# A change to a kernel

A Trainium2 kernel in raw Bass. Each change is traced through the code before it is run; then its result is given, and at the end why.

## The inputs

From the reference program:

~~~python
kernel_name = 'mk_adj_preln_d2_adj_512_f18b28'
~~~

The reference program's inputs, by name, type and shape:

~~~text
x: float32 [64, 256, 512]
adj: bool [64, 256, 256]
L0_gnn_Wq: float32 [512, 256]
L0_gnn_Wk: float32 [512, 256]
L0_gnn_Wv: float32 [512, 256]
L0_gnn_Wo: float32 [256, 512]
L0_gnn_bo: float32 [512]
L1_gnn_map_w: float32 [512, 512]
L1_gnn_map_b: float32 [512]
L1_gnn_q_w: float32 [512, 512]
L1_gnn_q_b: float32 [512]
L1_gnn_k_w: float32 [512, 512]
L1_gnn_k_b: float32 [512]
L1_gnn_gcn_map_w: float32 [512, 512]
L1_gnn_gcn_map_b: float32 [512]
L1_gnn_gcn_W: float32 [64, 64]
~~~

## The kernel

This version passes the check below. Parts that the changes do not touch are left out, as marked.

~~~python
from contextlib import ExitStack
import numpy as np
import concourse.bass as bass
from concourse import mybir
F32 = mybir.dt.float32
F32R = mybir.dt.float32r
U8 = mybir.dt.uint8
ALU = mybir.AluOpType
ACT = mybir.ActivationFunctionType
PASSES = ((0, 0), (0, 1), (1, 0))
LN_EPS = 1e-5
COS_EPS = 1e-8
# ... lines 13 to 19 stand in the diff
    DH = 64
    INNER = wq.shape[1]
    H0, H1 = INNER // DH, D // DH
# ... lines 23 to 45 stand in the diff
    with ctx:
        def sb(name, shape, dt=F32):
            return ctx.enter_context(nc.sbuf_tensor(name, shape, dt))
        w_qkv = sb("w_qkv", [128, 2, 3, KT, INNER], F32R)
        w_o = sb("w_o", [128, 2, PAIRS0, D], F32R)
        w_map = sb("w_map", [128, 2, KT, D], F32R)
        w_q = sb("w_q", [128, 2, KT, D], F32R)
        w_k = sb("w_k", [128, 2, KT, D], F32R)
        w_v = sb("w_v", [128, 2, KT, D], F32R)
        bias_o = sb("bias_o", [128, D])
        bias_v = sb("bias_v", [128, D])
        bias_m = sb("bias_m", [128, KT])
        bias_q = sb("bias_q", [128, KT])
        bias_k = sb("bias_k", [128, KT])
# ... lines 60 to 63 left out
        gcn_w = sb("gcn_w", [128, DH])
        gcn_b = sb("gcn_b", [128, H1 // 2])
        x_in = sb("x_in", [128, C, D])
        x_mid = sb("x_mid", [128, C, D])
# ... lines 68 to 73 stand in the diff
        ptm = sb("ptm", [128, H0, C * N])
        m32 = ptm[:, 0:2, :].rearrange("p a (b n) -> p (a b) n", n=N)
# ... lines 76 to 83 stand in the diff
        oT1 = sb("oT1", [128, N])
# ... lines 85 to 90 stand in the diff
        mask1 = sb("mask1", [128, C, N])
        keep = sb("keep", [128, C, 2])
# ... lines 93 to 108 left out
        bank = [ctx.enter_context(nc.psum_tensor(f"bank{b}", [128, 512], F32)) for b in range(8)]
        score_bank, gram_bank, t_bank = bank[0:2], bank[2:4], bank[0:2]
        v_bank = gram_bank
        def count(name):
            return ctx.enter_context(nc.semaphore(name))
        passed_sync, passed_gpsimd, passed_vector = count("passed_sync"), count("passed_gpsimd"), count("passed_vector")
        stage_in = [count(f"stage_in{k}") for k in range(4)]
        stage_hi = count("stage_hi")
        stage_lo = count("stage_lo")
        small_in = count("small_in")
        gcn_in = count("gcn_in")
        made = count("made")
        pick_made = count("pick_made")
        fold_full = count("fold_full")
# ... lines 123 to 128 stand in the diff
        stored = count("stored")
        product_full = count("product_full")
# ... lines 131 to 136 stand in the diff
        mask0_ready = count("mask0_ready")
        mid_ready = count("mid_ready")
# ... lines 139 to 148 left out
        score_full = count("score_full")
# ... lines 150 to 156 left out
        oT1_ready = count("oT1_ready")
        o_full = count("o_full")
# ... lines 159 to 166 stand in the diff
            body(G - 1, None, False)
        def steps(order, a, n, more):
            return [s for s in order if (isinstance(s, tuple) and a is not None)
                    or (isinstance(s, str) and n is not None and (more or s not in ("x", "adj", "stats0", "rstd0", "norm0")))]
        def flat(ap):
            return ap.rearrange("p a b -> p (a b)")
        def halves(w, dst):
            v = w.rearrange("(k p) n -> p k n", p=128)
            return [(v[:, 2 * i:2 * i + 2, :], [dst[:, s, 2 * i:2 * i + 2, :] for s in range(2)]) for i in range(KT // 2)]
# ... lines 176 to 190 stand in the diff
            with nc.allow_non_contiguous_dma("small biases, once"):
                sp.dma_start(x_in[:, :, :], x[0].rearrange("(c p) d -> p c d", p=128)).then_inc(x_loaded, 16)
                sp.dma_start(adj8[:, :, :], adj[0].rearrange("(c p) j -> p c j", p=128)).then_inc(adj_loaded, 16)
                for k, (src, _) in enumerate(PIECES):
                    if EARLIER[k]:
                        sp.wait_ge(stage_lo, EARLIER[k][-1] + 1)
                        sp.sem_inc(passed_sync, 1)
                    if k == 3:
# ... lines 199 to 204 stand in the diff
                    if kind == "x":
                        sp.wait_ge(h_ready, 4 * n + 2)
                        sp.sem_inc(passed_sync, 1)
# ... lines 208 to 213 stand in the diff
                        sp.dma_start(out[a].rearrange("(c p) d -> p c d", p=128), x_res[:, :, :]).then_inc(stored, 16)
                    elif kind == "move":
                        sp.wait_ge(product_done, out_of_psum(n, "wo1"))
                        sp.sem_inc(passed_sync, 1)
                        if a is not None:
# ... lines 219 to 225 stand in the diff
                        sp.wait_ge(keep_ready, n + 1)
                        sp.sem_inc(passed_sync, 1)
                        sp.dma_start(adj8[:, :, :], adj[n + 1].rearrange("(c p) j -> p c j", p=128)).then_inc(adj_loaded, 16)
# ... lines 229 to 232 left out
        def _(pool):
# ... lines 234 to 245 left out
            for r in range(2):
                pool.wait_ge(made, 7 + r)
                rows = pick_f[32 * r:32 * r + 8, :, :].rearrange("p t (e d) -> p t e d", d=DH)
# ... lines 249 to 261 left out
            with nc.allow_non_contiguous_dma("small biases, once"):
# ... lines 263 to 265 left out
                for half in range(2):
                    part = slice(64 * half, 64 * half + 64)
# ... lines 268 to 271 left out
            def body(a, n, more):
                for s in steps(POOL, a, n, more):
# ... lines 274 to 295 left out
                    elif kind == "back":
# ... lines 297 to 299 left out
                        part = x_res[:, :, 128 * p:128 * p + 128]
                        g.tensor_tensor(part, part, rel[:, :, :], ALU.add).then_inc(res_added, 1)
                    elif kind[:3] == "sum":
                        hd = int(kind[3])
                        pool.wait_ge(rsum0_done, H0 * n + hd + 1)
                        pool.sem_inc(passed_gpsimd, 1)
                        for c in range(C):
                            last = g.tensor_scalar(prob0[:, hd, c, :], prob0[:, hd, c, :], rsum0[:, hd, c:c + 1], 0.0, ALU.mult, ALU.add)
                        last.then_inc(prob0_done, 1)
                    elif kind == "rstd1":
# ... lines 310 to 316 stand in the diff
                            pool.wait_ge(masked, pairs(a, PAIRS1, 4))
                            pool.wait_ge(fac_steps, pairs(a, PAIRS1, 3))
                            pool.sem_inc(passed_gpsimd, 1)
                        g.tensor_scalar(mask1[:, :, :], adj8[:, :, :], MASKED_L1, 0.0, ALU.mult, ALU.add).then_inc(mask1_ready, 1)
                        for c in range(C):
                            first = adj8[:, c, 0:2]
# ... lines 323 to 332 left out
        def _(act):
            s_ = nc.scalar
            def split_high(k):
                act.wait_ge(stage_in[SLOT[k]], 16 * len(EARLIER[k]) + 16)
# ... lines 337 to 342 stand in the diff
            def body(a, n, more):
                for s in steps(SCALAR, a, n, more):
                    kind, p = s if isinstance(s, tuple) else (s, None)
# ... lines 346 to 354 stand in the diff
                            act.wait_ge(masked, pairs(a, p, 4) + 2 * e + c + 1)
                            e_sl = att[:, p % 2, e, c, :]
# ... lines 357 to 363 left out
                    elif kind == "value":
                        act.wait_ge(uv_full, pairs(a, p) + 1)
                        act.wait_ge(o_full, pairs(a, p))
                        s_.activation(oT1[:, :], v_bank[0][:, 0:N], ACT.Copy).then_inc(oT1_ready, 1)
# ... lines 368 to 374 stand in the diff
                        s_.activation(qkm[:, 0, 2 * w + t, :], bank[bank_of[kind]][:, 0:N], ACT.Copy).then_inc(high_done, 1)
                    elif kind == "av":
                        act.wait_ge(product_full, in_psum(n, kind))
                        s_.activation(flat(oT0[:, 0, :, :]), bank[bank_of[kind]][:, :], ACT.Copy).then_inc(high_done, 1)
                    elif kind in ("exp0", "exp1", "exp2", "exp3"):
                        hd = int(kind[3])
# ... lines 381 to 385 left out
                    elif kind[:2] == "pt":
                        if kind == "pt0":
# ... lines 388 to 408 stand in the diff
            dve.sem_inc(rel_done, PAIRS1)
            def row_stats(src, c):
# ... lines 411 to 427 left out
            def split_low(k):
                high, low = PIECES[k][1]
                dve.wait_ge(stage_hi, k + 1)
# ... lines 431 to 436 stand in the diff
                    if a is None and kind in SPLIT_LOW:
                        split_low(SPLIT_LOW[kind])
                    if a is None and kind == "s0":
# ... lines 440 to 455 stand in the diff
                            if kind == "s0":
                                dve.wait_ge(mask0_ready, n + 1)
# ... lines 458 to 492 left out
                    elif kind == "back":
# ... lines 494 to 496 left out
                        v_.scalar_tensor_tensor(rel[:, :, :].rearrange("p c (e d) -> p (c e) d", d=DH),
                                                v_bank[1][:, 0:N].rearrange("p (x d) -> p x d", d=DH), 0.0,
                                                fac1[:, p, :, :].rearrange("p c (e o) -> p (c e) o", o=1).to_broadcast([128, 2 * C, DH]),
# ... lines 500 to 506 stand in the diff
                        v_.tensor_tensor(qkm[:, 1, 2 * w + t, :], full[:, 0:N], qkm[:, 0, 2 * w + t, :].bitcast(F32), ALU.subtract).then_inc(product_done, 1)
                    elif kind == "v0":
                        v_.tensor_copy(flat(v0[:, :, :]), full[:, :]).then_inc(product_done, 1)
                    elif kind in ("s0", "s1", "s2", "s3"):
                        hd = int(kind[1])
# ... lines 512 to 516 left out
                    elif kind[:3] == "sum":
                        hd = int(kind[3])
# ... lines 519 to 522 left out
                    elif kind in ("wo0", "wo1"):
                        c = int(kind[2])
                        dve.wait_ge(mid_ready, 2 * n + c + 1)
                        v_.tensor_tensor(x_mid[:, c, :], full[:, :], x_mid[:, c, :], ALU.add).then_inc(product_done, 1)
                        dve.wait_ge(product_done, out_of_psum(n, kind))
# ... lines 528 to 538 stand in the diff
                        normalise(2 * n + 2, x_in)
                    elif kind == "stats0":
                        dve.wait_ge(x_loaded, 16 * n + 32)
# ... lines 542 to 556 stand in the diff
                        v_.tensor_copy(rnT[0:H1, :], full[0:H1, 0:N]).then_inc(rt_high, 1)
                        dve.wait_ge(rt_high, n + 1)
                        v_.tensor_tensor(rnT[32:32 + H1, :], full[0:H1, 0:N], rnT[0:H1, :].bitcast(F32), ALU.subtract).then_inc(product_done, 1)
# ... lines 560 to 566 stand in the diff
            pe.wait_ge(made, 9)
            pe.sem_inc(score_full, PAIRS1)
            pe.sem_inc(gram_full, PAIRS1)
# ... lines 570 to 599 stand in the diff
                        b = 2 * outer + c
                        last = t_.transpose(dst[:, b * 128:b * 128 + 128], src_of(outer, c), ident[:, :])
                return last
            def project(dst, w, t, rhs, chunks=range(KT)):
                for k in chunks:
                    for i, (ws, rs) in enumerate(PASSES):
                        last = t_.matmul(dst, w(ws, k)[:, t * 128:t * 128 + 128], rhs[:, rs, k, :],
                                         start=(k == 0 and i == 0), stop=(k == KT - 1 and i == 2))
                return last
            def project_rows(dst, lhs, chunks, c, w):
                for k in range(chunks):
                    for i, (ls, ws) in enumerate(PASSES):
                        last = t_.matmul(dst, lhs[:, ls, k, c * 128:c * 128 + 128], w(ws, k),
                                         start=(k == 0 and i == 0), stop=(k == chunks - 1 and i == 2))
                return last
            def head_products(banks, left, right):
                last = [None, None]
                for c in range(C):
                    for i, (ls, rs) in enumerate(PASSES):
                        for e in range(2):
                            r = slice(64 * e, 64 * e + 64)
                            last[e] = t_.matmul(banks[e][:, c * N:c * N + N], left[r, ls, c * 128:c * 128 + 128], right[r, rs, :],
                                                start=(i == 0), stop=(i == 2))
                return last
# ... lines 624 to 629 left out
            def body(a, n, more):
# ... lines 631 to 648 stand in the diff
                        head_products(gram_bank, nrm[:, :, p, :], nrm[:, :, p, :])[1].then_inc(gram_full, 1)
                    elif kind in ("turn_a", "turn_b"):
                        e = "ab".index(kind[5])
                        pe.wait_ge(gated, pairs(a, p, 4) + 2 * e + 2)
                        transposes(t_bank[e], lambda jc, c: att[:, p % 2, e, c, jc * 128:jc * 128 + 128]).then_inc(t_full, 1)
# ... lines 654 to 660 stand in the diff
                        for c in range(C):
                            last = t_.transpose(v_bank[1][:, c * 128:c * 128 + 128], oT1[:, c * 128:c * 128 + 128], ident[:, :])
                        last.then_inc(o_full, 1)
# ... lines 664 to 742 stand in the diff
           L1_gnn_q_b, L1_gnn_k_w, L1_gnn_k_b, L1_gnn_gcn_map_w, L1_gnn_gcn_map_b, L1_gnn_gcn_W):
    import concourse.bacc as bacc
    from concourse.bass_utils import run_bass_kernel_spmd
    def rows(a):
        return np.ascontiguousarray(a)
# ... lines 748 to 754 stand in the diff
        "gcn_t": rows(np.asarray(L1_gnn_gcn_W).T),
# ... lines 756 to 762 left out
~~~

## The check

Each version is built for the chip and then run in the instruction-level simulator with its race detector on. The run must end, and the outputs must be finite and agree with the reference within bounds. A version can fail by a data race, a semaphore race, a deadlock, NaN or inf, wrong values, a read of memory that it has not written, or a refusal by the build. The simulator fills memory that was never written with NaN and refuses most reads of bytes that still belong to an earlier tile.

## Change 1, to the kernel above

~~~diff
--- before.py
+++ after.py
@@ -13,7 +13,7 @@
 COS_THRESHOLD = 0.1
 MASKED_L1 = -1e10
 FLT_MAX = float(np.finfo(np.float32).max)
-def gnn_two_layers(nc, x, adj, wq, wk, wv, wo, bo, map_t, map_b, q_t, q_b, k_t, k_b, gcn_map, gcn_map_b, gcn_t, out):
+def gnn_two_layers(nc, x, adj, wq, wk, wv, wo, bo, map_t, map_rows, map_b, q_t, q_b, k_t, k_b, gcn_map, gcn_map_b, gcn_t, out):
     G, N, D = x.shape
     C = N // 128
     KT = D // 128
@@ -23,23 +23,34 @@
     PAIRS0, PAIRS1 = H0 // 2, H1 // 2
     SCALE = DH ** -0.5
     assert (C, KT, H0, H1) == (2, 4, 4, 8)
-    TENSOR = ["ht0a", "ht0b", "qk0", "qk1", ("score", 0), ("cos", 0), "qk2", "s0", "s1", "qk3", "v0", ("turn_a", 0), ("turn_b", 0), "s2", "s3", ("value", 0), "pt0", "pt1", ("back", 0), ("score", 1), ("cos", 1), "pt2", "pt3", "av", ("turn_a", 1), ("turn_b", 1), "wo0", ("value", 1), "wo1", ("back", 1), ("score", 2), ("cos", 2), "ht1a", "ht1b", "m0", ("turn_a", 2), ("turn_b", 2), "m1", ("value", 2), "m2", ("back", 2), ("score", 3), ("cos", 3), "m3", "ss", "q0", ("turn_a", 3), ("turn_b", 3), "k0", "rt", "q1", ("value", 3), "vv0", ("back", 3), "k1", "bc0", "bc1", "vv1", "q2", "k2", "q3", "k3"]
-    SCALAR = ["ht0a", "ht0b", ("unit", 0), ("unit", 1), "qk0", "qk1", ("exp_a", 0), ("exp_b", 0), "qk2", "qk3", "exp0", "exp1", ("turn_a", 0), ("turn_b", 0), "exp2", "exp3", ("value", 0), "pt0", "pt1", ("exp_a", 1), ("exp_b", 1), "pt2", "pt3", "av", ("turn_a", 1), ("turn_b", 1), ("value", 1), ("exp_a", 2), ("exp_b", 2), "ht1a", "ht1b", "m0", ("turn_a", 2), ("turn_b", 2), "m1", ("value", 2), "m2", ("exp_a", 3), ("exp_b", 3), "m3", "q0", ("turn_a", 3), ("turn_b", 3), "k0", "q1", ("value", 3), "k1", "q2", "k2", "q3", "k3"]
-    VECTOR = ["ht0a", "ht0b", "qk0", "qk1", ("score_a", 0), ("score_b", 0), "qk2", "s0", "s1", ("cos_a", 0), ("cos_b", 0), ("factor", 0), "qk3", "sum0", "v0", "s2", "s3", "sum1", "sum2", "sum3", ("back", 0), ("score_a", 1), ("score_b", 1), ("cos_a", 1), ("cos_b", 1), ("factor", 1), "av", "wo0", "wo1", "norm1", ("back", 1), ("score_a", 2), ("score_b", 2), "ht1a", "ht1b", ("cos_a", 2), ("cos_b", 2), ("factor", 2), "stats0", "m0", "m1", "m2", ("back", 2), ("score_a", 3), ("score_b", 3), "norm0", "m3", ("cos_a", 3), ("cos_b", 3), ("factor", 3), "ss", "q0", "k0", "rt", "q1", "vv0", ("back", 3), "k1", "bc0", "bc1", "vv1", "q2", "k2", "q3", "k3"]
+    TENSOR = [("q", 0), ("k", 0), "ht0a", "ht0b", "qk0", "qk1", ("score", 0), ("cos", 0), ("q", 1), ("k", 1), ("vv", 0), ("vv", 1), "qk2", "s0", "s1", "qk3", "v0", ("turn_a", 0), ("turn_b", 0), "s2", "s3", ("value", 0), "pt0", "pt1", ("back", 0), ("score", 1), ("cos", 1), ("q", 2), ("k", 2), "pt2", "pt3", "av", ("turn_a", 1), ("turn_b", 1), "wo0", ("value", 1), "wo1", ("back", 1), ("score", 2), ("cos", 2), ("q", 3), ("k", 3), "ht1a", "ht1b", "m0", ("turn_a", 2), ("turn_b", 2), "m1", ("value", 2), "m2", ("back", 2), ("score", 3), ("cos", 3), "m3", "ss", ("turn_a", 3), ("turn_b", 3), "rt", ("value", 3), ("back", 3), "bc0", "bc1"]
+    SCALAR = [("q", 0), ("k", 0), "ht0a", "ht0b", ("unit", 0), ("unit", 1), "qk0", "qk1", ("exp_a", 0), ("exp_b", 0), ("q", 1), ("k", 1), "qk2", "qk3", "exp0", "exp1", ("turn_a", 0), ("turn_b", 0), "exp2", "exp3", ("value", 0), "pt0", "pt1", ("exp_a", 1), ("exp_b", 1), ("q", 2), ("k", 2), "pt2", "pt3", "av", ("turn_a", 1), ("turn_b", 1), ("value", 1), ("exp_a", 2), ("exp_b", 2), ("q", 3), ("k", 3), "ht1a", "ht1b", "m0", ("turn_a", 2), ("turn_b", 2), "m1", ("value", 2), "m2", ("exp_a", 3), ("exp_b", 3), "m3", ("turn_a", 3), ("turn_b", 3), ("value", 3)]
+    VECTOR = [("q", 0), ("k", 0), "ht0a", "ht0b", "qk0", "qk1", ("score_a", 0), ("score_b", 0), "qk2", "s0", "s1", ("cos_a", 0), ("cos_b", 0), ("factor", 0), ("q", 1), ("k", 1), ("vv", 0), ("vv", 1), "qk3", "sum0", "v0", "s2", "s3", "sum1", "sum2", "sum3", ("back", 0), ("score_a", 1), ("score_b", 1), ("cos_a", 1), ("cos_b", 1), ("factor", 1), ("q", 2), ("k", 2), "av", "wo0", "wo1", "norm1", ("back", 1), ("score_a", 2), ("score_b", 2), "ht1a", "ht1b", ("cos_a", 2), ("cos_b", 2), ("factor", 2), ("q", 3), ("k", 3), "stats0", ("back", 2), ("score_a", 3), ("score_b", 3), "norm0", ("cos_a", 3), ("cos_b", 3), ("factor", 3), "ss", "rt", ("back", 3), "bc0", "bc1"]
     POOL = [("unit", 0), ("unit", 1), "mask0", "mid", "sum0", "sum1", "sum2", "sum3", ("back", 0), "rstd1", ("back", 1), "m0", "m1", "m2", "rstd0", ("back", 2), "m3", "pow", ("back", 3), "mask1"]
     PBANKS = 4
     SYNC = ["x", ("out", 0), "move", "adj"]
-    PRODUCTS = [s for s in TENSOR if isinstance(s, str)]
+    PRODUCTS = [s for s in TENSOR if isinstance(s, str) or s[0] in ("q", "k", "vv")]
+    OWN = [s for s in PRODUCTS if isinstance(s, str)]
+    LATER = [s for s in PRODUCTS if isinstance(s, tuple)]
     bank_of = {s: 4 + k % PBANKS for k, s in enumerate(PRODUCTS)}
-    TURNED = [s for s in PRODUCTS if s[:2] == "pt"]
-    BY_VECTOR = [s for s in VECTOR if s in PRODUCTS]
-    HIGHS = [s for s in SCALAR if s[:2] in ("ht", "qk", "av") or (isinstance(s, str) and s[0] in "mqk" and s[1].isdigit())]
+    TURNED = [s for s in OWN if s[:2] == "pt"]
+    MAPPED = [s for s in OWN if s in ("m0", "m1", "m2", "m3")]
+    BY_VECTOR = [s for s in VECTOR if s in OWN]
+    LATER_BY_VECTOR = [s for s in VECTOR if s in LATER]
+    HIGHS = [s for s in SCALAR if s[:2] in ("ht", "qk", "av")]
+    LATER_HIGHS = [s for s in SCALAR if s in LATER]
     def in_psum(n, name):
-        return len(PRODUCTS) * n + PRODUCTS.index(name) + 1
+        return len(OWN) * n + OWN.index(name) + 1
     def out_of_psum(n, name):
         return len(BY_VECTOR) * (n + 1) + BY_VECTOR.index(name) + 1
     def high_of(n, name):
         return len(HIGHS) * n + HIGHS.index(name) + 1
+    def later_in_psum(a, step):
+        return len(LATER) * a + LATER.index(step) + 1
+    def later_out_of_psum(a, step):
+        return len(LATER_BY_VECTOR) * (a + 1) + LATER_BY_VECTOR.index(step) + 1
+    def later_high_of(a, step):
+        return len(LATER_HIGHS) * a + LATER_HIGHS.index(step) + 1
     def pairs(a, p, steps=1):
         return steps * PAIRS1 * (a + 1) + steps * p
     ctx = ExitStack()
@@ -68,6 +79,7 @@
         x_res = sb("x_res", [128, C, D])
         h = sb("h", [128, C, D])
         hT = sb("hT", [128, 2, KT, N], F32R)
+        gT = sb("gT", [128, 2, KT, N], F32R)
         qkm = sb("qkm", [128, 2, KT, N], F32R)
         v0 = sb("v0", [128, C, INNER])
         prob0 = sb("prob0", [128, H0, C, N])
@@ -76,8 +88,8 @@
         msq = ptm[:, 2:4, :].rearrange("p a (b n) -> p (a b) n", n=N)
         oT0 = sb("oT0", [128, 2, PAIRS0, N], F32R)
         nrm = sb("nrm", [128, 2, KT, N], F32R)
-        q1 = sb("q1", [128, 2, KT, N], F32R)
-        k1 = sb("k1", [128, 2, KT, N], F32R)
+        q1 = sb("q1", [128, 2, 2, N], F32R)
+        k1 = sb("k1", [128, 2, 2, N], F32R)
         v1 = sb("v1", [128, C, D])
         att = sb("att", [128, 2, 2, C, N])
         uT = sb("uT", [128, 2, C * N])
@@ -85,6 +97,7 @@
         pick_f = uT[:, 0, :].rearrange("p (t m) -> p t m", m=128)
         gcn_bb = v1[:, 0, :].rearrange("p (h m) -> p h m", m=128)
         gcn_rows = att[:, :, :, :, :].rearrange("p a b c n -> p (a b c n)").rearrange("p (h d) -> p h d", d=D)
+        map_raw = att[:, :, :, :, :].rearrange("p a b c n -> p (a b c n)").rearrange("p (h d) -> p h d", d=D)
         rel = sb("rel", [128, C, 128])
         adj8 = sb("adj8", [128, C, N], U8)
         mask0 = sb("mask0", [128, C, N])
@@ -123,6 +136,9 @@
         fold_half = count("fold_half")
         fold_hi = count("fold_hi")
         fold_done = count("fold_done")
+        map_raw_in = count("map_raw_in")
+        q_raw_in = count("q_raw_in")
+        k_raw_in = count("k_raw_in")
         x_loaded = count("x_loaded")
         adj_loaded = count("adj_loaded")
         res_moved = count("res_moved")
@@ -131,6 +147,10 @@
         product_done = count("product_done")
         high_done = count("high_done")
         pT_ready = count("pT_ready")
+        m_ready = count("m_ready")
+        later_full = count("later_full")
+        later_done = count("later_done")
+        later_high = count("later_high")
         stat_done = count("stat_done")
         var_done = count("var_done")
         h_ready = count("h_ready")
@@ -159,8 +179,10 @@
         fac_steps = count("fac_steps")
         rel_done = count("rel_done")
         res_added = count("res_added")
-        def rounds(eng, body):
+        def rounds(eng, body, join=None):
             body(None, 0, True)
+            if join is not None:
+                join()
             with nc.Fori(0, G - 2, engines=[eng.engine], hint_back_edge=True) as a:
                 body(a, a + 1, True)
             body(G - 2, G - 1, False)
@@ -176,15 +198,30 @@
         PIECES = [(w.rearrange("(k p) n -> p k n", p=128), [w_qkv[:, s, i, :, :] for s in range(2)])
                   for i, w in enumerate((wq, wk, wv))]
         PIECES += [(wo.rearrange("(k p) n -> p k n", p=128), [w_o[:, s, :, :] for s in range(2)])]
-        PIECES += halves(map_t, w_map) + halves(q_t, w_q) + halves(k_t, w_k)
+        PIECES += halves(map_t, w_map)
         slots = [flat(t[:, :, :]) for t in (x_mid, x_res, v1, uT)]
-        SLOT = [0, 1, 2, 3, 0, 1, 3, 1, 3, 1]
+        SLOT = [0, 1, 2, 3, 0, 1]
+        q_raw = [slots[k].rearrange("p (k d) -> p k d", d=D) for k in (1, 3)]
+        k_raw = [slots[k].rearrange("p (k d) -> p k d", d=D) for k in (2, 1)]
+        by_rows = lambda w: w.rearrange("(k p) n -> p k n", p=128)
         EARLIER = [[j for j in range(k) if SLOT[j] == SLOT[k]] for k in range(len(PIECES))]
-        SPLIT_HIGH = {"qk0": 4, "qk2": 5, "exp0": 6, "exp1": 7, "pt0": 8, "pt2": 9}
-        SPLIT_LOW = {"qk1": 4, "qk3": 5, "sum0": 6, "sum1": 7, "av": 8, "wo0": 9}
-        FOLD = {"s2": 0, "pt0": 1, "av": 2, "wo0": 3, "ht1a": 4}
-        FOLD_HIGH = {"exp3": 0, "pt1": 1, "av": 2, "ht1a": 3}
-        FOLD_LOW = {"sum3": 0, "av": 1, "wo0": 2, "ht1a": 3, "ht1b": 4}
+        def at(order, names, first):
+            return {s: first + i for i, s in enumerate(s for s in order if s in names)}
+        SPLIT_HIGH = at(SCALAR, ("qk0", "qk2"), 4)
+        SPLIT_LOW = at(VECTOR, ("qk1", "qk3"), 4)
+        BIAS_V, BIAS_Q, BIAS_K = 4, 5, 10
+        VALUE_W, QUERY_W, KEY_W = range(0, 4), range(6, 10), range(11, 15)
+        FOLDS = 15
+        FOLD = {"s2": (0, 1), "pt0": (2, 3), "av": (4,), "ht1a": (5, 6), "m0": (7,), "m1": (8,), "m2": (9,),
+                "ss": (10, 11, 12), "rt": (13, 14)}
+        FOLD_HIGH = {"exp2": (0,), "exp3": (1,), "pt1": (2,), "pt2": (3,), "m0": (6, 7), "m1": (8,), "m2": (9,)}
+        FOLD_LOW = {"sum2": (0, 1), "av": (2, 3), "wo0": (4,), "ht1b": (5,), "ss": (6, 7, 8, 9), "rt": (10, 11, 12),
+                    "bc0": (13, 14)}
+        HIGH_FOLDS = [f for f in range(FOLDS) if f not in (BIAS_V, BIAS_Q, BIAS_K)]
+        def folded(f, half):
+            if f in VALUE_W:
+                return w_v[:, half, f, :]
+            return w_q[:, half, f - QUERY_W[0], :] if f in QUERY_W else w_k[:, half, f - KEY_W[0], :]
         block = ctx.enter_context(nc.Block())
         @block.sync
         def _(sp):
@@ -199,6 +236,10 @@
                         sp.wait_ge(pick_made, 1)
                     dst = slots[SLOT[k]].rearrange("p (a n) -> p a n", n=src.shape[2])
                     sp.dma_start(dst, src).then_inc(stage_in[SLOT[k]], 16)
+                for i, k in ((1, 4), (0, 6)):
+                    sp.wait_ge(stage_lo, k)
+                    sp.sem_inc(passed_sync, 1)
+                    sp.dma_start(q_raw[i], by_rows(q_t)[:, 2 * i:2 * i + 2, :]).then_inc(q_raw_in, 16)
             def body(a, n, more):
                 for s in steps(SYNC, a, n, more):
                     kind, p = s if isinstance(s, tuple) else (s, None)
@@ -208,6 +249,14 @@
                         sp.wait_ge(mid_ready, 2 * n + 2)
                         sp.sem_inc(passed_sync, 1)
                         sp.dma_start(x_in[:, :, :], x[n + 1].rearrange("(c p) d -> p c d", p=128)).then_inc(x_loaded, 16)
+                        if a is None:
+                            sp.wait_ge(fold_full, VALUE_W[-1] + 1)
+                            sp.sem_inc(passed_sync, 1)
+                            sp.dma_start(map_raw, by_rows(map_rows)).then_inc(map_raw_in, 16)
+                            for i, f in ((0, BIAS_V), (1, QUERY_W[-1])):
+                                sp.wait_ge(fold_full, f + 1)
+                                sp.sem_inc(passed_sync, 1)
+                                sp.dma_start(k_raw[i], by_rows(k_t)[:, 2 * i:2 * i + 2, :]).then_inc(k_raw_in, 16)
                     elif kind == "out":
                         sp.wait_ge(res_added, pairs(a, PAIRS1))
                         sp.sem_inc(passed_sync, 1)
@@ -219,7 +268,7 @@
                             sp.wait_ge(stored, 16 * a + 16)
                             sp.sem_inc(passed_sync, 1)
                         else:
-                            sp.wait_ge(stage_lo, len(PIECES))
+                            sp.wait_ge(fold_full, FOLDS)
                             sp.sem_inc(passed_sync, 1)
                         sp.dma_start(x_res[:, :, :], x_mid[:, :, :]).then_inc(res_moved, 16)
                     elif kind == "adj":
@@ -310,7 +359,7 @@
                         rstd_of(2 * n + 1)
                     elif kind in ("m0", "m1", "m2", "m3"):
                         t = int(kind[1])
-                        pool.wait_ge(product_done, out_of_psum(n, kind))
+                        pool.wait_ge(m_ready, KT * n + t + 1)
                         g.tensor_tensor(msq[:, t, :], m32[:, t, :], m32[:, t, :], ALU.mult).then_inc(msq_done, 1)
                     elif kind == "mask1":
                         if a is not None:
@@ -337,6 +386,13 @@
                 s_.activation(flat(PIECES[k][1][0]), slots[SLOT[k]], ACT.Copy).then_inc(stage_hi, 1)
             for k in range(4):
                 split_high(k)
+            def fold_high(f):
+                act.wait_ge(fold_full, f + 1)
+                s_.activation(folded(f, 0), bank[f % 4][:, :], ACT.Copy).then_inc(fold_hi, 1)
+            def join():
+                for f in KEY_W:
+                    fold_high(f)
+                act.wait_ge(fold_done, FOLDS)
             act.sem_inc(exp1_done, 4 * PAIRS1)
             act.sem_inc(uT_ready, 2 * PAIRS1)
             act.sem_inc(oT1_ready, PAIRS1)
@@ -346,9 +402,14 @@
                     if a is None and kind in SPLIT_HIGH:
                         split_high(SPLIT_HIGH[kind])
                     if a is None and kind in FOLD_HIGH:
-                        kt = FOLD_HIGH[kind]
-                        act.wait_ge(fold_full, kt + 1)
-                        s_.activation(w_v[:, 0, kt, :], bank[kt][:, :], ACT.Copy).then_inc(fold_hi, 1)
+                        for f in FOLD_HIGH[kind]:
+                            fold_high(f)
+                    if kind in ("q", "k"):
+                        dst, bias = {"q": (q1, bias_q), "k": (k1, bias_k)}[kind]
+                        act.wait_ge(later_full, later_in_psum(a, s))
+                        act.wait_ge(score_full, pairs(a, p - 1))
+                        s_.activation(dst[:, 0, p % 2, :], bank[bank_of[s]][:, 0:N], ACT.Identity, bias=bias[:, p:p + 1]).then_inc(later_high, 1)
+                        continue
                     if kind in ("exp_a", "exp_b"):
                         e = "ab".index(kind[4])
                         for c in range(C):
@@ -368,7 +429,10 @@
                     elif kind[:2] == "ht":
                         t = 2 * "ab".index(kind[3])
                         act.wait_ge(product_full, in_psum(n, kind))
-                        s_.activation(flat(hT[:, 0, t:t + 2, :]), bank[bank_of[kind]][:, :], ACT.Relu).then_inc(high_done, 1)
+                        if kind[2] == "1" and a is not None:
+                            act.wait_ge(later_full, len(LATER) * (a + 1))
+                        dst = hT if kind[2] == "0" else gT
+                        s_.activation(flat(dst[:, 0, t:t + 2, :]), bank[bank_of[kind]][:, :], ACT.Relu).then_inc(high_done, 1)
                     elif kind[:2] == "qk":
                         w, t = int(kind[2]) % 2, int(kind[2]) // 2
                         act.wait_ge(product_full, in_psum(n, kind))
@@ -388,21 +452,21 @@
                             act.wait_ge(nlow_done, 2 * n + 2)
                         act.wait_ge(product_full, in_psum(n, kind))
                         s_.activation(ptm[:, int(kind[2]), :], bank[bank_of[kind]][:, :], ACT.Copy).then_inc(pT_ready, 1)
-                    elif kind[0] in "mqk" and kind[1].isdigit():
+                    elif kind in MAPPED:
                         t = int(kind[1])
-                        dst, bias = {"m": (qkm, bias_m), "q": (q1, bias_q), "k": (k1, bias_k)}[kind[0]]
                         if a is None and kind == "m0":
                             act.wait_ge(small_in, 64)
                         act.wait_ge(product_full, in_psum(n, kind))
-                        s_.activation(dst[:, 0, t, :], bank[bank_of[kind]][:, 0:N], ACT.Identity, bias=bias[:, t:t + 1]).then_inc(high_done, 1)
+                        s_.activation(m32[:, t, :], bank[bank_of[kind]][:, 0:N], ACT.Identity, bias=bias_m[:, t:t + 1]).then_inc(m_ready, 1)
                     elif kind == "unit":
                         act.wait_ge(product_done, out_of_psum(a, f"bc{p}"))
                         s_.activation(flat(nrm[:, 0, 2 * p:2 * p + 2, :]), flat(m32[:, 2 * p:2 * p + 2, :]), ACT.Copy).then_inc(nhigh_done, 1)
-            rounds(act, body)
+            rounds(act, body, join)
         @block.vector
         def _(dve):
             v_ = nc.vector
             dve.sem_inc(product_done, len(BY_VECTOR))
+            dve.sem_inc(later_done, len(LATER_BY_VECTOR))
             dve.sem_inc(masked, 4 * PAIRS1)
             dve.sem_inc(gated, 4 * PAIRS1)
             dve.sem_inc(fac_steps, 3 * PAIRS1)
@@ -431,6 +495,21 @@
                 v_.tensor_tensor(flat(low), slots[SLOT[k]], flat(high).bitcast(F32), ALU.subtract).then_inc(stage_lo, 1)
             for k in range(4):
                 split_low(k)
+            def fold_low(f):
+                if f in HIGH_FOLDS:
+                    dve.wait_ge(fold_hi, HIGH_FOLDS.index(f) + 1)
+                    v_.tensor_tensor(folded(f, 1), bank[f % 4][:, :], folded(f, 0).bitcast(F32), ALU.subtract).then_inc(fold_done, 1)
+                elif f == BIAS_V:
+                    dve.wait_ge(fold_full, f + 1)
+                    v_.tensor_copy(bias_v[:, :], bank[f % 4][:, :]).then_inc(fold_done, 1)
+                else:
+                    bias = bias_q if f == BIAS_Q else bias_k
+                    dve.wait_ge(small_in, 64)
+                    dve.wait_ge(fold_full, f + 1)
+                    v_.tensor_tensor(bias[:, :], bank[f % 4][:, 0:KT], bias[:, :], ALU.add).then_inc(fold_done, 1)
+            def join():
+                dve.wait_ge(fold_done, FOLDS)
+                dve.sem_inc(passed_vector, 1)
             def body(a, n, more):
                 for s in steps(VECTOR, a, n, more):
                     kind, p = s if isinstance(s, tuple) else (s, None)
@@ -440,16 +519,20 @@
                         v_.memset(rnT[:, :].bitcast(F32), 0.0).then_inc(pick_made, 1)
                         dve.wait_ge(gcn_in, 96)
                         v_.tensor_copy(gcn_bb[:, :, :], gcn_b[:, :].rearrange("p (h o) -> p h o", o=1).to_broadcast([128, H1 // 2, 128])).then_inc(pick_made, 1)
-                    if a is None and kind == "m0":
-                        dve.wait_ge(small_in, 64)
                     if a is None and kind in FOLD_LOW:
-                        kt = FOLD_LOW[kind]
-                        if kt < KT:
-                            dve.wait_ge(fold_hi, kt + 1)
-                            v_.tensor_tensor(w_v[:, 1, kt, :], bank[kt][:, :], w_v[:, 0, kt, :].bitcast(F32), ALU.subtract).then_inc(fold_done, 1)
+                        for f in FOLD_LOW[kind]:
+                            fold_low(f)
+                    if kind in ("q", "k", "vv"):
+                        full = bank[bank_of[s]]
+                        dve.wait_ge(later_full, later_in_psum(a, s))
+                        if kind == "vv":
+                            v_.tensor_tensor(v1[:, p, :], full[:, :], bias_v[:, :], ALU.add).then_inc(later_done, 1)
                         else:
-                            dve.wait_ge(fold_full, KT + 1)
-                            v_.tensor_copy(bias_v[:, :], bank[0][:, :]).then_inc(fold_done, 1)
+                            dst, bias = {"q": (q1, bias_q), "k": (k1, bias_k)}[kind]
+                            dve.wait_ge(later_high, later_high_of(a, s))
+                            v_.scalar_tensor_tensor(dst[:, 1, p % 2, :], full[:, 0:N], bias[:, p:p + 1], dst[:, 0, p % 2, :].bitcast(F32),
+                                                    ALU.add, ALU.subtract).then_inc(later_done, 1)
+                        continue
                     if kind in BY_VECTOR:
                         full = bank[bank_of[kind]]
                         if kind in ("s0", "s1", "s2", "s3"):
@@ -500,7 +583,8 @@
                                                 ALU.max, ALU.mult).then_inc(rel_done, 1)
                     elif kind[:2] == "ht":
                         t = 2 * "ab".index(kind[3])
-                        v_.scalar_tensor_tensor(flat(hT[:, 1, t:t + 2, :]), full[:, :], 0.0, flat(hT[:, 0, t:t + 2, :]).bitcast(F32),
+                        dst = hT if kind[2] == "0" else gT
+                        v_.scalar_tensor_tensor(flat(dst[:, 1, t:t + 2, :]), full[:, :], 0.0, flat(dst[:, 0, t:t + 2, :]).bitcast(F32),
                                                 ALU.max, ALU.subtract).then_inc(product_done, 1)
                     elif kind[:2] == "qk":
                         w, t = int(kind[2]) % 2, int(kind[2]) // 2
@@ -528,11 +612,6 @@
                         row_stats(x_mid, c)
                         if c == 1:
                             mean_var(2 * n + 1)
-                    elif kind in ("m0", "m1", "m2", "m3"):
-                        t = int(kind[1])
-                        v_.tensor_scalar(m32[:, t, :], full[:, 0:N], bias_m[:, t:t + 1], None, ALU.add)
-                        v_.scalar_tensor_tensor(qkm[:, 1, t, :], full[:, 0:N], bias_m[:, t:t + 1], qkm[:, 0, t, :].bitcast(F32),
-                                                ALU.add, ALU.subtract).then_inc(product_done, 1)
                     elif kind == "norm1":
                         normalise(2 * n + 1, x_mid)
                     elif kind == "norm0":
@@ -542,15 +621,6 @@
                         row_stats(x_in, 0)
                         row_stats(x_in, 1)
                         mean_var(2 * n + 2)
-                    elif kind in ("vv0", "vv1"):
-                        if a is None:
-                            dve.wait_ge(fold_done, KT + 1)
-                        v_.tensor_tensor(v1[:, int(kind[2]), :], full[:, :], bias_v[:, :], ALU.add).then_inc(product_done, 1)
-                    elif kind[0] in "qk" and kind[1].isdigit():
-                        t = int(kind[1])
-                        dst, bias = {"q": (q1, bias_q), "k": (k1, bias_k)}[kind[0]]
-                        v_.scalar_tensor_tensor(dst[:, 1, t, :], full[:, 0:N], bias[:, t:t + 1], dst[:, 0, t, :].bitcast(F32),
-                                                ALU.add, ALU.subtract).then_inc(product_done, 1)
                     elif kind == "ss":
                         v_.tensor_scalar(ssq[:, :], full[:, 0:C * H1], COS_EPS * COS_EPS, None, ALU.max).then_inc(product_done, 1)
                     elif kind == "rt":
@@ -560,7 +630,7 @@
                     elif kind in ("bc0", "bc1"):
                         t = 2 * int(kind[2])
                         v_.tensor_tensor(flat(m32[:, t:t + 2, :]), full[:, :], flat(m32[:, t:t + 2, :]), ALU.mult).then_inc(product_done, 1)
-            rounds(dve, body)
+            rounds(dve, body, join)
         @block.tensor
         def _(pe):
             t_ = nc.tensor
@@ -570,30 +640,66 @@
             pe.sem_inc(t_full, 2 * PAIRS1)
             pe.sem_inc(uv_full, PAIRS1)
             pe.sem_inc(o_full, PAIRS1)
-            def fold(kt):
-                if kt == 0:
-                    pe.wait_ge(pick_made, 3)
-                if kt == KT:
-                    pe.wait_ge(fold_done, KT)
-                for half in range(2):
-                    part = slice(64 * half, 64 * half + 64)
-                    for i in range(4):
-                        hd = 4 * half + i
-                        left = gcn_rows[part, i, kt * 128:kt * 128 + 128] if kt < KT else gcn_bb[part, i, :]
-                        last = t_.matmul(bank[kt % KT][:, hd * DH:hd * DH + DH], left, gcn_w[part, :], start=True, stop=True)
-                    if half == 0:
-                        last.then_inc(fold_half, 1)
-                        pe.wait_ge(fold_half, kt + 1)
+            def fold(f):
+                if f >= 4:
+                    pe.wait_ge(fold_done, f - 3)
+                full = bank[f % 4]
+                if f in VALUE_W or f == BIAS_V:
+                    if f == 0:
+                        pe.wait_ge(pick_made, 3)
+                    for half in range(2):
+                        part = slice(64 * half, 64 * half + 64)
+                        for i in range(4):
+                            hd = 4 * half + i
+                            left = gcn_rows[part, i, f * 128:f * 128 + 128] if f in VALUE_W else gcn_bb[part, i, :]
+                            last = t_.matmul(full[:, hd * DH:hd * DH + DH], left, gcn_w[part, :], start=True, stop=True)
+                        if half == 0:
+                            last.then_inc(fold_half, 1)
+                            pe.wait_ge(fold_half, f + 1)
+                    last.then_inc(fold_full, 1)
+                    return
+                query = f == BIAS_Q or f in QUERY_W
+                raw = (lambda k: q_raw[k // 2][:, k % 2, :]) if query else (lambda k: k_raw[k // 2][:, k % 2, :])
+                if f in (BIAS_Q, BIAS_K):
+                    if query:
+                        pe.wait_ge(small_in, 64)
+                        pe.wait_ge(map_raw_in, 16)
+                        pe.wait_ge(q_raw_in, 32)
+                    else:
+                        pe.wait_ge(k_raw_in, 32)
+                    for t in range(KT):
+                        for k in range(KT):
+                            last = t_.matmul(full[:, t:t + 1], raw(k)[:, t * 128:t * 128 + 128], bias_m[:, k:k + 1], start=(k == 0), stop=(k == KT - 1))
+                else:
+                    t = f - (QUERY_W if query else KEY_W)[0]
+                    for k in range(KT):
+                        last = t_.matmul(full[:, :], map_raw[:, k, t * 128:t * 128 + 128], raw(k), start=(k == 0), stop=(k == KT - 1))
                 last.then_inc(fold_full, 1)
-            def empty(n, name):
-                k = PRODUCTS.index(name) - 1
-                while bank_of[PRODUCTS[k]] != bank_of[name]:
+            def join():
+                pe.wait_ge(fold_done, FOLDS)
+            def empty(a, n, step):
+                here = lambda s: n is not None if isinstance(s, str) else a is not None
+                k, back = PRODUCTS.index(step), 0
+                while True:
                     k -= 1
-                m = n if k >= 0 else n - 1
-                if PRODUCTS[k] in TURNED:
-                    pe.wait_ge(pT_ready, H0 * m + TURNED.index(PRODUCTS[k]) + 1)
+                    if k < 0:
+                        k, back = k + len(PRODUCTS), 1
+                    user = PRODUCTS[k]
+                    if bank_of[user] == bank_of[step] and (back or here(user)):
+                        break
+                if isinstance(user, tuple):
+                    if a is not None:
+                        pe.wait_ge(later_done, later_out_of_psum(a - back, user))
+                    return
+                m = G - 1 if n is None else n - back
+                if user in TURNED:
+                    if a is not None or not back:
+                        pe.wait_ge(pT_ready, H0 * m + TURNED.index(user) + 1)
+                elif user in MAPPED:
+                    if a is not None or not back:
+                        pe.wait_ge(m_ready, KT * m + MAPPED.index(user) + 1)
                 else:
-                    pe.wait_ge(product_done, out_of_psum(m, PRODUCTS[k]))
+                    pe.wait_ge(product_done, out_of_psum(m, user))
             def transposes(dst, src_of):
                 for outer in range(2):
                     for c in range(C):
@@ -631,18 +737,27 @@
                 for s in steps(TENSOR, a, n, more):
                     kind, p = s if isinstance(s, tuple) else (s, None)
                     if a is None and kind in FOLD:
-                        fold(FOLD[kind])
-                    if a is None and kind in ("qk0", "wo0", "m0", "q0", "k0", "vv0"):
-                        if kind == "vv0":
-                            pe.wait_ge(fold_done, KT + 1)
+                        for f in FOLD[kind]:
+                            fold(f)
+                    if a is None and kind in ("qk0", "wo0", "m0"):
+                        pe.wait_ge(stage_lo, {"qk0": 3, "wo0": 4, "m0": 6}[kind])
+                    if s in PRODUCTS:
+                        full = bank[bank_of[s]]
+                    if kind in ("q", "k", "vv"):
+                        pe.wait_ge(product_done, out_of_psum(a, "ht1b"))
+                        empty(a, n, s)
+                        if kind == "vv":
+                            last = project_rows(full[:, :], gT, KT, p, lambda s2, k: w_v[:, s2, k, :])
                         else:
-                            pe.wait_ge(stage_lo, {"qk0": 3, "wo0": 4, "m0": 6, "q0": 8, "k0": 10}[kind])
-                    if kind in PRODUCTS:
-                        full = bank[bank_of[kind]]
+                            w = {"q": w_q, "k": w_k}[kind]
+                            last = project(full[:, 0:N], lambda s2, k: w[:, s2, k, :], p, gT)
+                        last.then_inc(later_full, 1)
+                        continue
                     if kind == "score":
-                        pe.wait_ge(product_done, out_of_psum(a, f"k{p}"))
+                        pe.wait_ge(later_done, later_out_of_psum(a, ("q", p)))
+                        pe.wait_ge(later_done, later_out_of_psum(a, ("k", p)))
                         pe.wait_ge(uT_ready, pairs(a, p, 2))
-                        head_products(score_bank, q1[:, :, p, :], k1[:, :, p, :])[1].then_inc(score_full, 1)
+                        head_products(score_bank, q1[:, :, p % 2, :], k1[:, :, p % 2, :])[1].then_inc(score_full, 1)
                     elif kind == "cos":
                         pe.wait_ge(nlow_done, 2 * a + 2 + p // 2 + 1)
                         pe.wait_ge(rel_done, pairs(a, p))
@@ -654,7 +769,7 @@
                     elif kind == "value":
                         pe.wait_ge(uT_ready, pairs(a, p, 2) + 2)
                         if p == 0:
-                            pe.wait_ge(product_done, out_of_psum(a, "vv1"))
+                            pe.wait_ge(later_done, later_out_of_psum(a, ("vv", 1)))
                         values(v_bank[0][:, 0:N], v1, 2 * p, lambda e, jc: uT[:, e, jc * N:jc * N + N]).then_inc(uv_full, 1)
                     elif kind == "back":
                         pe.wait_ge(oT1_ready, pairs(a, p) + 1)
@@ -664,79 +779,70 @@
                     elif kind[:2] == "ht":
                         t = 2 * "ab".index(kind[3])
                         pe.wait_ge(h_ready, 4 * n + (2 if kind[2] == "0" else 4))
-                        empty(n, kind)
+                        empty(a, n, kind)
                         transposes(full, lambda k, c: h[:, c, (t + k) * 128:(t + k + 1) * 128]).then_inc(product_full, 1)
                     elif kind[:2] == "qk":
                         w, t = int(kind[2]) % 2, int(kind[2]) // 2
-                        empty(n, kind)
+                        empty(a, n, kind)
                         for chunks in (range(2), range(2, 4)):
                             pe.wait_ge(product_done, out_of_psum(n, "ht0a" if chunks[0] == 0 else "ht0b"))
                             last = project(full[:, 0:N], lambda s2, k: w_qkv[:, s2, w, k, :], t, hT, chunks)
                         last.then_inc(product_full, 1)
                     elif kind == "v0":
                         pe.wait_ge(product_done, out_of_psum(n, "ht0b"))
-                        empty(n, kind)
+                        empty(a, n, kind)
                         for c in range(C):
                             last = project_rows(full[:, c * INNER:c * INNER + INNER], hT, KT, c, lambda s2, k: w_qkv[:, s2, 2, k, :])
                         last.then_inc(product_full, 1)
                     elif kind in ("s0", "s2"):
                         t = int(kind[1]) // 2
                         pe.wait_ge(product_done, out_of_psum(n, f"qk{2 * t + 1}"))
-                        empty(n, f"s{2 * t}")
-                        empty(n, f"s{2 * t + 1}")
+                        empty(a, n, f"s{2 * t}")
+                        empty(a, n, f"s{2 * t + 1}")
                         pair_banks = [full, bank[bank_of[f"s{2 * t + 1}"]]]
                         for last in head_products(pair_banks, qkm[:, :, t, :], qkm[:, :, 2 + t, :]):
                             last.then_inc(product_full, 1)
                     elif kind[:2] == "pt":
                         hd = int(kind[2])
                         pe.wait_ge(prob0_done, H0 * n + hd + 1)
-                        empty(n, kind)
+                        empty(a, n, kind)
                         transposes(full, lambda jc, c: prob0[:, hd, c, jc * 128:jc * 128 + 128]).then_inc(product_full, 1)
                     elif kind == "av":
                         pe.wait_ge(pT_ready, H0 * n + H0)
-                        empty(n, kind)
+                        empty(a, n, kind)
                         for t in range(PAIRS0):
                             last = values(full[:, t * N:t * N + N], v0, 2 * t, lambda e, jc: ptm[:, 2 * t + e, jc * N:jc * N + N])
                         last.then_inc(product_full, 1)
                     elif kind in ("wo0", "wo1"):
                         pe.wait_ge(product_done, out_of_psum(n, "av"))
-                        empty(n, kind)
+                        empty(a, n, kind)
                         project_rows(full[:, :], oT0, PAIRS0, int(kind[2]), lambda s2, k: w_o[:, s2, k, :]).then_inc(product_full, 1)
                     elif kind in ("m0", "m1", "m2", "m3"):
-                        empty(n, kind)
+                        empty(a, n, kind)
                         for chunks in (range(2), range(2, 4)):
                             pe.wait_ge(product_done, out_of_psum(n, "ht1a" if chunks[0] == 0 else "ht1b"))
-                            last = project(full[:, 0:N], lambda s2, k: w_map[:, s2, k, :], int(kind[1]), hT, chunks)
+                            last = project(full[:, 0:N], lambda s2, k: w_map[:, s2, k, :], int(kind[1]), gT, chunks)
                         last.then_inc(product_full, 1)
-                    elif kind in ("vv0", "vv1"):
-                        pe.wait_ge(product_done, out_of_psum(n, "ht1b"))
-                        empty(n, kind)
-                        project_rows(full[:, :], hT, KT, int(kind[2]), lambda s2, k: w_v[:, s2, k, :]).then_inc(product_full, 1)
-                    elif kind[0] in "qk" and kind[1].isdigit():
-                        pe.wait_ge(product_done, out_of_psum(n, "m3"))
-                        empty(n, kind)
-                        w = {"q": w_q, "k": w_k}[kind[0]]
-                        project(full[:, 0:N], lambda s2, k: w[:, s2, k, :], int(kind[1]), qkm).then_inc(product_full, 1)
                     elif kind == "ss":
                         pe.wait_ge(msq_done, KT * n + KT)
-                        empty(n, kind)
+                        empty(a, n, kind)
                         for t in range(KT):
                             for c in range(C):
                                 last = t_.matmul(full[:, c * H1 + 2 * t:c * H1 + 2 * t + 2], msq[:, t, c * 128:c * 128 + 128], half_of[:, :], start=True, stop=True)
                         last.then_inc(product_full, 1)
                     elif kind == "rt":
                         pe.wait_ge(rn_done, n + 1)
-                        empty(n, kind)
+                        empty(a, n, kind)
                         for c in range(C):
                             last = t_.transpose(full[0:H1, c * 128:c * 128 + 128], rn[:, c * H1:c * H1 + H1], ident[:, :])
                         last.then_inc(product_full, 1)
                     elif kind in ("bc0", "bc1"):
                         pe.wait_ge(product_done, out_of_psum(n, "rt"))
-                        empty(n, kind)
+                        empty(a, n, kind)
                         for t in range(2):
                             last = t_.matmul(full[:, t * N:t * N + N], pick[:, 2 * int(kind[2]) + t, :], rnT[:, :], start=True, stop=True)
                         last.then_inc(product_full, 1)
-            rounds(pe, body)
+            rounds(pe, body, join)
 def build(nc, args):
     gnn_two_layers(nc, *args)
 def kernel(x, adj, L0_gnn_Wq, L0_gnn_Wk, L0_gnn_Wv, L0_gnn_Wo, L0_gnn_bo, L1_gnn_map_w, L1_gnn_map_b, L1_gnn_q_w,
@@ -748,7 +854,7 @@
     arrays = {
         "x": rows(x), "adj": rows(adj),
         "wq": rows(L0_gnn_Wq), "wk": rows(L0_gnn_Wk), "wv": rows(L0_gnn_Wv), "wo": rows(L0_gnn_Wo), "bo": rows(L0_gnn_bo),
-        "map_t": rows(np.asarray(L1_gnn_map_w).T), "map_b": rows(L1_gnn_map_b),
+        "map_t": rows(np.asarray(L1_gnn_map_w).T), "map_rows": rows(L1_gnn_map_w), "map_b": rows(L1_gnn_map_b),
         "q_t": rows(np.asarray(L1_gnn_q_w).T), "q_b": rows(L1_gnn_q_b),
         "k_t": rows(np.asarray(L1_gnn_k_w).T), "k_b": rows(L1_gnn_k_b),
         "gcn_map": rows(L1_gnn_gcn_map_w), "gcn_map_b": rows(L1_gnn_gcn_map_b),
~~~

### Trace

1. Hunks in order.
 - Signature: adds `map_rows`.
 - Schedules: the q, k, vv projections become tuple steps run for `a`; `PRODUCTS` mixes strings (`OWN`) and tuples (`LATER`); counting helpers are added.
 - Buffers: new `gT`; `q1`/`k1` shrink to two slots; `map_raw` aliases `att`.
 - Semaphores: `map_raw_in`, `q_raw_in`, `k_raw_in`, `m_ready`, `later_full`, `later_done`, `later_high`. `rounds` gains `join`.
 - Staging: six pieces, raw loads of q and k into slots, 15 folds in banks 0-3.
 - Sync: raw DMAs; the move waits on `fold_full`.
 - Pool: `m_ready`. Scalar: folds, q/k, `gT`, m into `m32`. Vector: folds, q/k/vv; the m steps go.
 - Tensor: new `fold`, `empty`, projections from `gT`. Host: `map_rows`.

2. Bank numbering. `bank_of = {s: 4 + k % PBANKS ...}` over PRODUCTS gives: q0 0, k0 1, ht0a 2, ht0b 3, qk0 4, qk1 5, q1 6, k1 7, vv0 8, vv1 9, qk2 10, s0 11, s1 12, qk3 13, v0 14, s2 15, s3 16, pt0 17, pt1 18, q2 19, k2 20, pt2 21, pt3 22, av 23, wo0 24, wo1 25, q3 26, k3 27, ht1a 28, ht1b 29, m0-m3 30-33, ss 34, rt 35, bc0 36, bc1 37. There are 38, so the wrap is not a multiple of four; `empty` searches by bank. q0 finds bc0, k0 bc1, ht0a ss, ht0b rt. With `n` None, `m = G - 1`, equal to `a`. These wraps name the right earlier round.

3. Does the first call, `body(None, 0, True)`, run? Tuples are dropped by `steps`. qk2 (bank 6) skips q1, since `here` is false, and waits for ht0a. m0 (30) skips q3 and waits for pt3 with m=0. qk0 skips q0, wraps to bc0 with m=-1, and the initial `product_done` increment covers that. No block arises here.

4. Folds in that round. `pe.wait_ge(fold_done, f - 3)`: fold 6 at ht1a needs 3 done; fold 7 at m0 needs 4; fold 8 needs 5; fold 9 needs 6, and Vector does fold 5 at ht1b. Fold 10 at ss waits for `k_raw_in` 32; Sync sends the second half after `fold_full` 10, which fold 9 supplies at m2. Fold 10 also needs `fold_done` 7, and Vector reaches 6-9 at its own ss step. Scalar leaves 11-14 to `join`, which it reaches after m3. Vector's rt waits for those highs. Fold 14 needs 11 done, namely fold 10. All of this closes.

5. Staging aliases. Sync loads `q_raw[1]` (uT) after `stage_lo` 4 and `q_raw[0]` (x_res) after 6, once the splits have read them. `map_raw` replaces `gcn_rows` after `fold_full` 4. `k_raw[0]` replaces `gcn_bb` after fold 4, the BIAS_V fold; `k_raw[1]` replaces `q_raw[0]` after fold 9. `x_res` is filled by the move only after `fold_full` 15. `att` is next written after Vector's `join`, `dve.wait_ge(fold_done, FOLDS)`. Ordered.

6. `m32` is now written by Scalar. Is Vector's bc read ordered? The Pool squares wait for `m_ready`, ss waits for `msq_done`, then rn, rt and bc follow. Reuse by pt0 keeps `act.wait_ge(nlow_done, 2 * n + 2)`. That is sound.

7. `q1`/`k1` slots. Scalar waits for `score_full` at `pairs(a, p - 1)`; for p=2 that is 4(a+1)+1, and the initial 4 makes it mean score 0 of this round has finished. The slot is free. `gT` is overwritten after `act.wait_ge(later_full, len(LATER) * (a + 1))`, ten products. Also ordered.

8. Now a round with both `a` and `n`, first a=0, n=1 (in the loop). Tensor's order is: ... qk1, score 0, cos 0, q1, k1, vv0, vv1, qk2, s0, s1, qk3. Vector's order is: ... qk1, score_a 0, score_b 0, **qk2, s0, s1**, cos_a 0, cos_b 0, factor 0, **q1, k1, vv0, vv1**, qk3. The two engines take q1 and qk2 in opposite orders. Is there a dependency both ways?

9. Tensor side. At qk2, `empty(a, n, kind)` starts from index 10, bank 4+2=6, and walks to index 6, which is ("q", 1) in the same bank. `here` is true because `a` is not None. The code then executes `pe.wait_ge(later_done, later_out_of_psum(a - back, user))` with back 0. For a=0: 10*1 + 2 + 1 = 13. `later_done` started at 10; Vector's q0 and k0 raise it to 12. The 13th increment is Vector's q1 step, `...ALU.add, ALU.subtract).then_inc(later_done, 1)`. So Tensor's qk2 matmul is not issued before Vector has done q1.

10. Vector side. Its qk2 step subtracts `qkm[:, 0, ...]`, written by Scalar, from `full`. Part of the common wait code is left out, so the exact wait line is unseen. The operand needs Scalar's qk2, which shows `act.wait_ge(product_full, in_psum(n, kind))`, fed by Tensor's qk2. Could Vector pass without waiting? Then it would read data not yet made; the first round works only with such a wait. Vector therefore sits at qk2 until Tensor issues qk2.

11. Does anything break the cycle? Vector's stream is program order, and the Trainium skill describes its queue as strict FIFO with each engine having its own instruction stream, so q1 cannot overtake qk2. No other instruction increments `later_done`: only the initial `sem_inc`, and the q, k and vv steps. Tensor's wait sits in its own stream ahead of the matmul. So Tensor waits for `later_done` 13, Scalar for `product_full` of qk2, and Vector for that high half. Nothing moves.

12. Similar pairs: s0 (11) finds k1 (7) and s1 (12) finds vv0 (8), both likewise after s0 and s1 in Vector's order. They repeat the same inversion. Later ones agree: pt2 (21) finds pt0 (17); av (23) finds q2 (19), and Vector has q2 before av.

13. Weighing: the first round looks orderly, as do aliases and slot reuse. The first round with tuples meets a certain cycle over bank 6 between Tensor's qk2 and Vector's q1, on every schedule and independent of timing. No earlier race was found. The forecast is a deadlock.

Verdict before the run: it deadlocks (chance of passing: 3 in 100).

### Result

The version deadlocked.

~~~text
DeadlockException: Deadlock detected!
simulate(): machine quiescent with 6 timeline(s) still parked — deadlock:
  Core 0: PE waits for DVE, DVE waits for PE.
  The program has branches, so an instruction said to be still to come may never run.
  Core 0: PE is stuck at I-2729 (EventSemaphore, just before kernel.py:712): later_done (Sem130) is 12 and must be >= 13. DVE I-1283 (TensorScalarPtr, kernel.py:533) adds 1 on each pass of its loop, and DVE is stuck in that loop at I-1349; 29 more instructions would add to it.
  Core 0: DVE is stuck at I-1349 (RegisterAlu, just before kernel.py:591): product_full (Sem124) is 32 and must be >= 33. PE I-2578 (Matmult, kernel.py:707) adds 1 on each pass of its loop, and PE is stuck in that loop at I-2729; 55 more instructions would add to it.
  Core 0: PL is stuck at I-303 (EventSemaphore, just before kernel.py:356): rsum0_done (Sem138) is 4 and must be >= 5. DVE I-1429 (Reciprocal, kernel.py:604) would add 1, but comes 42 instructions after I-1349, where DVE is stuck; 7 more instructions would add to it.
  Core 0: ACT is stuck at I-646 (Activation, kernel.py:439): product_full (Sem124) is 32 and must be >= 33. PE I-2578 (Matmult, kernel.py:707) adds 1 on each pass of its loop, and PE is stuck in that loop at I-2729; 55 more instructions would add to it.
  Core 0: SP is stuck at I-123 (EventSemaphore, just before kernel.py:263): res_added (Sem159) is 4 and must be >= 8. PL I-326 (TensorTensor, kernel.py:350) would add 1, but comes 16 instructions after I-303, where PL is stuck; 11 more instructions would add to it.
~~~

## Trying a fix

Steps 9 to 12 found it: PE needs `later_done` 13, Vector's ("q", 1), while DVE needs `product_full` 33, Tensor's "qk2". Vector must take ("q", 1) to ("vv", 1) before "qk2", as Tensor and Scalar do; that also cures step 12's pairs.

~~~diff
--- before.py
+++ after.py
@@ -26,5 +26,5 @@
     TENSOR = [("q", 0), ("k", 0), "ht0a", "ht0b", "qk0", "qk1", ("score", 0), ("cos", 0), ("q", 1), ("k", 1), ("vv", 0), ("vv", 1), "qk2", "s0", "s1", "qk3", "v0", ("turn_a", 0), ("turn_b", 0), "s2", "s3", ("value", 0), "pt0", "pt1", ("back", 0), ("score", 1), ("cos", 1), ("q", 2), ("k", 2), "pt2", "pt3", "av", ("turn_a", 1), ("turn_b", 1), "wo0", ("value", 1), "wo1", ("back", 1), ("score", 2), ("cos", 2), ("q", 3), ("k", 3), "ht1a", "ht1b", "m0", ("turn_a", 2), ("turn_b", 2), "m1", ("value", 2), "m2", ("back", 2), ("score", 3), ("cos", 3), "m3", "ss", ("turn_a", 3), ("turn_b", 3), "rt", ("value", 3), ("back", 3), "bc0", "bc1"]
     SCALAR = [("q", 0), ("k", 0), "ht0a", "ht0b", ("unit", 0), ("unit", 1), "qk0", "qk1", ("exp_a", 0), ("exp_b", 0), ("q", 1), ("k", 1), "qk2", "qk3", "exp0", "exp1", ("turn_a", 0), ("turn_b", 0), "exp2", "exp3", ("value", 0), "pt0", "pt1", ("exp_a", 1), ("exp_b", 1), ("q", 2), ("k", 2), "pt2", "pt3", "av", ("turn_a", 1), ("turn_b", 1), ("value", 1), ("exp_a", 2), ("exp_b", 2), ("q", 3), ("k", 3), "ht1a", "ht1b", "m0", ("turn_a", 2), ("turn_b", 2), "m1", ("value", 2), "m2", ("exp_a", 3), ("exp_b", 3), "m3", ("turn_a", 3), ("turn_b", 3), ("value", 3)]
-    VECTOR = [("q", 0), ("k", 0), "ht0a", "ht0b", "qk0", "qk1", ("score_a", 0), ("score_b", 0), "qk2", "s0", "s1", ("cos_a", 0), ("cos_b", 0), ("factor", 0), ("q", 1), ("k", 1), ("vv", 0), ("vv", 1), "qk3", "sum0", "v0", "s2", "s3", "sum1", "sum2", "sum3", ("back", 0), ("score_a", 1), ("score_b", 1), ("cos_a", 1), ("cos_b", 1), ("factor", 1), ("q", 2), ("k", 2), "av", "wo0", "wo1", "norm1", ("back", 1), ("score_a", 2), ("score_b", 2), "ht1a", "ht1b", ("cos_a", 2), ("cos_b", 2), ("factor", 2), ("q", 3), ("k", 3), "stats0", ("back", 2), ("score_a", 3), ("score_b", 3), "norm0", ("cos_a", 3), ("cos_b", 3), ("factor", 3), "ss", "rt", ("back", 3), "bc0", "bc1"]
+    VECTOR = [("q", 0), ("k", 0), "ht0a", "ht0b", "qk0", "qk1", ("score_a", 0), ("score_b", 0), ("q", 1), ("k", 1), ("vv", 0), ("vv", 1), "qk2", "s0", "s1", ("cos_a", 0), ("cos_b", 0), ("factor", 0), "qk3", "sum0", "v0", "s2", "s3", "sum1", "sum2", "sum3", ("back", 0), ("score_a", 1), ("score_b", 1), ("cos_a", 1), ("cos_b", 1), ("factor", 1), ("q", 2), ("k", 2), "av", "wo0", "wo1", "norm1", ("back", 1), ("score_a", 2), ("score_b", 2), "ht1a", "ht1b", ("cos_a", 2), ("cos_b", 2), ("factor", 2), ("q", 3), ("k", 3), "stats0", ("back", 2), ("score_a", 3), ("score_b", 3), "norm0", ("cos_a", 3), ("cos_b", 3), ("factor", 3), "ss", "rt", ("back", 3), "bc0", "bc1"]
     POOL = [("unit", 0), ("unit", 1), "mask0", "mid", "sum0", "sum1", "sum2", "sum3", ("back", 0), "rstd1", ("back", 1), "m0", "m1", "m2", "rstd0", ("back", 2), "m3", "pow", ("back", 3), "mask1"]
     PBANKS = 4
~~~

Tensor's ("q", 1) needs only "ht0a" and the earlier round, and Scalar reaches it after `exp_b`, whose scores Vector has already masked. Vector can therefore empty all four banks before "qk2". The relative orders in `BY_VECTOR` and `LATER_BY_VECTOR` stay as they were, so no count changes, and the later bank pairs agree. The remaining risk is a race or wrong values in the rounds that the deadlock hid; a pass is likely. Chance of passing: 82 in 100.

The patched version passed the check.

The run passed, not on a chip: the patch cures the fault and gives up `cos_a`, `cos_b` and `factor` 0 before `("q", 1)` on Vector. "must" is too strong: `("vv", 1)` already preceded "qk3", its bank's next user, and `("k", 1)` and `("vv", 0)` need only precede "s0". "as Tensor and Scalar do" is false of vv: `SCALAR` has none. That scores are "already masked" rests on left-out lines. Moving "qk2" to "s1" ahead in `TENSOR`, and "qk2" in `SCALAR`, was not run.

## Why change 1 failed

The deciding rule comes from the code: `empty` holds a product until its bank's previous user is out, so, where both fall in the same round, the engine that empties the bank must list that user before any step that needs the new product. Before the change qk2's previous user was ht0a, which Vector lists first. The Trainium skill's architecture overview says each engine has its own instruction stream, synchronised only by semaphores, so a chip would hang too (not run).

The trace in hindsight. The trace's forecast was right; steps 8 to 10 decided it, and the passing patched version agrees.

Step 11 is false in "Vector for that high half": DVE is stuck on `product_full`, which Scalar awaits as well. The cycle is the same.

Step 10 rested on left-out lines for Vector's wait and inferred that one exists. The result settles this by naming `product_full`.

Step 4 is too broad in "Vector's rt waits for those highs": `FOLD_LOW` gives rt the folds 10, 11 and 12, so rt waits for the highs of 11 and 12 only, and those of 13 and 14 are awaited at bc0. The first round closes all the same.

Step 12's inversions follow from the code, though the run stopped before reaching them. The patched version lacks them.

To carry over. When steps are interleaved into per-engine order lists that share rotating banks, find each step's previous user of its bank, and, where both fall in the same round, check that the engine emptying that bank lists the previous user before any step that needs the new product. Do this for a round in which both sets of steps run, since the first round may skip one set.
